# A change to a kernel

A Trainium2 kernel in raw Bass. Each change is traced through the code before it is run; then its result is given, and at the end why.

## The inputs

From the reference program:

~~~python
kernel_name = 'mk_macaron_d1_jaxref_r8_5de910'
_drawn_inputs = setup_inputs
def setup_inputs(seed: int=0):
    np.random.seed(seed)
    _w = jnp.asarray
    def _L0_attn_setup():
        import jax, jax.numpy as jnp
        import numpy as np
        BATCH, SEQ, D_MODEL, STATE_DIM = (8, 256, 128, 128)
        def _cayley_circulant_eigenvalues(a_params, n):
            half_n = n // 2
            a_full = jnp.zeros((n,), dtype=a_params.dtype)
            a_full = a_full.at[1:half_n].set(a_params[:half_n - 1])
            a_full = a_full.at[half_n + 1:].set(-a_params[:half_n - 1][::-1])
            omega = jnp.fft.fft(a_full).imag
            w2 = omega * omega
            denom = 1.0 + w2
            return ((1.0 - w2) / denom + 1j * (-2.0 * omega / denom)).astype(jnp.complex64)
        key = jax.random.key(seed)
        k1, k2, k3, k4 = jax.random.split(key, 4)
        u = jax.random.normal(k1, (BATCH, SEQ, D_MODEL), dtype=jnp.float32)
        a_params = jax.random.normal(k2, (STATE_DIM // 2,), dtype=jnp.float32) * 0.1
        B_w = jax.random.normal(k3, (STATE_DIM, D_MODEL), dtype=jnp.float32) / np.sqrt(D_MODEL).astype(np.float32)
        C_w = jax.random.normal(k4, (D_MODEL, STATE_DIM), dtype=jnp.float32) / np.sqrt(STATE_DIM).astype(np.float32)
        D = jnp.zeros((D_MODEL,), dtype=jnp.float32)
        return {'u': u, 'a_params': a_params, 'B_w': B_w, 'C_w': C_w, 'D': D}
    _L0_attn_in = _L0_attn_setup()
    def _L0_ffn_setup():
        import jax, jax.numpy as jnp
        import numpy as np
        B, S, D = (4, 256, 128)
        E = 8
        F = 512
        T = B * S
        CAP = 160
        key = jax.random.key(seed)
        k1, k2, k3, k4 = jax.random.split(key, 4)
        inputs = jax.random.normal(k1, (B, S, D), dtype=jnp.float32)
        gate_w = jax.random.normal(k2, (D, E), dtype=jnp.float32) / np.sqrt(D)
        w1 = jax.random.normal(k3, (E, D, F), dtype=jnp.float32) / np.sqrt(D)
        w2 = jax.random.normal(k4, (E, F, D), dtype=jnp.float32) / np.sqrt(F)
        return {'inputs': inputs, 'gate_w': gate_w, 'w1': w1, 'w2': w2}
    _L0_ffn_in = _L0_ffn_setup()
    _d = {'L0_attn_u': _L0_attn_in['u'], 'L0_attn_a_params': _L0_attn_in['a_params'], 'L0_attn_B_w': _L0_attn_in['B_w'], 'L0_attn_C_w': _L0_attn_in['C_w'], 'L0_attn_D': _L0_attn_in['D'], 'L0_ffn_gate_w': _L0_ffn_in['gate_w'], 'L0_ffn_w1': _L0_ffn_in['w1'], 'L0_ffn_w2': _L0_ffn_in['w2']}
    _x0 = _d['L0_attn_u']
    _d['L0_attn_u'] = jax.random.normal(jax.random.fold_in(jax.random.key(seed), 1), (8, 512, 128), dtype=_x0.dtype)
    del _x0
    return _d
def setup_inputs(seed=0):
    import zlib
    import numpy as np
    out = dict(_drawn_inputs(seed))
    spreads = {'L0_attn_D': (0.0, 0.8)}
    factors = {}
    for name, (base, spread) in spreads.items():
        noise = np.random.default_rng([zlib.crc32(name.encode()), seed]).standard_normal(out[name].shape)
        drawn = base * np.exp(spread * noise) if base else spread * noise
        out[name] = jnp.asarray(drawn.astype(out[name].dtype))
    for name, factor in factors.items():
        out[name] = (out[name] * factor).astype(out[name].dtype)
    return out
~~~

## The kernel

This version passes the check below. Parts that the changes do not touch are left out, as marked.

~~~python
import concourse.bass as bass
from concourse import mybir
from contextlib import ExitStack
def macaron_moe_ssm_kernel(nc, x_in, x_turned, a_params, b_w, c_w, c_w_turned, d_skip, gate_w, w1, w2,
                           const_center, const_first, const_early, const_late, out):
    F32, F16, BF16, I16, I32, U32 = (mybir.dt.float32, mybir.dt.float16, mybir.dt.bfloat16, mybir.dt.int16,
                                     mybir.dt.int32, mybir.dt.uint32)
    ALU, ACT, AX = mybir.AluOpType, mybir.ActivationFunctionType, mybir.AxisListType.X
    NB, SEQ, D = x_in.shape
    E, _, F = w1.shape
    P = 128
    T = NB * SEQ
    TB = SEQ // P
    NG = SEQ // TB
    PITCH = D + E
    NT = T // P
    CAP = 160
    SLOTS = E * CAP
    NS = SLOTS // P
    FC = F // P
    HC = FC // 2
    Q = 32
    SW = 64
    NSTRIP = SLOTS // SW
    PIECES = [[(0, NB)], [(0, 3), (3, 6), (6, NB)]]
    TURNED = [(0, 4), (4, NB)]
    HALF = NT // 2
    HS = NS // 2
    ROUTE_FROM = PIECES[1][0][1]
    RANKS = [2, 6]
    AHEAD = 4
    ROW_BANK = [3, 3, 3, 3, 2, 3, 2, 3, 2, 3]
    W1_BANK = [0, 1, 0, 1, 0, 1, 3, 3]
    SKIP = 2.0 * T
    EPS = 1e-5
    ctx = ExitStack()
    with ctx:
        def sb(name, shape, dt=F32):
            return ctx.enter_context(nc.sbuf_tensor(name, shape, dt))
        def sem(name):
            return ctx.enter_context(nc.semaphore(name))
        pair = [ctx.enter_context(nc.psum_tensor(f"pair{i}", [P, 1024], F32)) for i in range(4)]
# ... lines 43 to 48 left out
        def part(n):
            at[0] += n
            return ce[:, at[0] - n:at[0]]
# ... lines 52 to 66 left out
        eps = sb("eps", [P, 1])
# ... lines 68 to 106 left out
        xcT = sb("xcT", [P, SLOTS])
        gstat = sb("gstat", [P, NS, 6])
        gmv = sb("gmv", [P, NS, 2])
        gsd = sb("gsd", [P, NS])
        table_load = sb("table_load", [P, 2])
        grs = sb("grs", [P, NS])
        lg = sb("lg", [P, NS, E])
        lgx = sb("lgx", [P, NS])
        pe_ = sb("prob_e", [P, NS, E])
        psm = sb("prob_sum", [P, NS])
        prc = sb("prob_rc", [P, NS])
        gscale = sb("gscale", [P, NS])
        hT = sb("hT", [P, 2, FC, CAP])
        eoT = sb("eoT", [P, SLOTS])
        xnew = sb("xnew", [P, NS, D])
        om = sb("om", [P, 4])
        c1 = sb("c1", [P, TB + 1])
        s1 = sb("s1", [P, TB + 1])
        ct = sb("ct", [P, NG + 1])
        st = sb("st", [P, NG + 1])
        tmp = sb("tmp", [P, 2, NG // 2])
        xj = sb("xj", [P, TB, D])
        xj_part = sb("xj_part", [P, TB, D])
        vt = sb("vt", [P, TB, P])
        gg = sb("gg", [P, 2, PITCH])
        gt_part = sb("gt_part", [P, TB, PITCH])
        gt = sb("gt", [P, TB, PITCH])
# ... lines 134 to 136 left out
        lgs = sb("lgs", [P, NT, E])
        lgu = sb("lgu", [P, NT, E])
        lgy = sb("lgy", [P, NT, E])
        sstat = sb("sstat", [P, 2, TB, 6])
        smv = sb("smv", [P, NB, TB, 2])
        ssd = sb("ssd", [P, NB, TB])
        srs = sb("srs", [P, NB, TB])
        snb = sb("snb", [P, NB, TB])
        u = sb("u", [P, 3, TB, D])
# ... lines 146 to 152 left out
        x1_dram = nc.dram_tensor("x1_scratch", [T, D], F32, kind="Internal").ap()
        x_rows = x_in.rearrange("b s d -> (b s) d")
        out_rows = out.rearrange("b s d -> (b s) d")
        def tiles(rows, b):
            return rows[b * SEQ:(b + 1) * SEQ, :].rearrange("(p c) d -> p c d", c=TB)
        warm_set, eps_set, place_set, d_center = sem("warm_set"), sem("eps_set"), sem("place_set"), sem("d_center")
        d_first, d_early, d_late, d_gate, d_par, d_bw, d_cw, d_cwT, d_dsk = (
            sem(f"d_{n}") for n in ("first", "early", "late", "gate", "par", "bw", "cw", "cwT", "dsk"))
        d_w1 = [sem(f"d_w1_{i}") for i in range(E // 2)]
        d_w2 = [sem(f"d_w2_{i}") for i in range(2)]
        d_xt = [sem(f"d_xt{q}") for q in range(NB // 2)]
        d_x1 = [sem(f"d_x1_{b}") for b in range(NB)]
        d_fill = sem("d_fill")
        d_gather = [sem(f"d_gather{j}") for j in range(NS)]
        d_scatter = sem("d_scatter")
        d_out = sem("d_out")
        pool_set, pool_chain, dve_chain, rev_set = sem("pool_set"), sem("pool_chain"), sem("dve_chain"), sem("rev_set")
        gate_ps, gate_sb, omega_ps = sem("gate_ps"), sem("gate_sb"), sem("omega_ps")
        cg_ps, cg_sb, bh_ps, x0_sb, gh_ps, gg_sb = (sem(n) for n in ("cg_ps", "cg_sb", "bh_ps", "x0_sb", "gh_ps",
                                                                      "gg_sb"))
        xj_r, vt_ps, vt_sb, k_ps, k_sb, k0_sb, gate_parts, out_table = (
            sem(n) for n in ("xj_r", "vt_ps", "vt_sb", "k_ps", "k_sb", "k0_sb", "gate_parts", "out_table"))
        logits, act_chain = sem("logits"), sem("act_chain")
        lgT_ps, lgT_sb = sem("lgT_ps"), sem("lgT_sb")
        def piece(n, k):
            return n * len(PIECES[0]) + k
        def hot_parts(n, k):
            t0, t1 = (b * TB for b in PIECES[n][k])
            return [(t0, (t0 + t1) // 2), ((t0 + t1) // 2, t1)] if n == 0 else [(t0, t1)]
        def parts_before(n, k):
            return sum(len(hot_parts(m, j)) for m in range(2) for j in range(len(PIECES[m])) if (m, j) < (n, k))
        marked, ranked, rank_read, hot, placed, indexed = (sem(n) for n in ("marked", "ranked", "rank_read", "hot",
                                                                            "placed", "indexed"))
        w1c_ps, w1c_sb = sem("w1c_ps"), sem("w1c_sb")
        rated, slotT_ps, slotT_sb, slot_logits = (sem(n) for n in ("rated", "slotT_ps", "slotT_sb", "slot_logits"))
        gsd_r, lg_r, pe_r = (sem(n) for n in ("gsd_r", "lg_r", "pe_r"))
        h_ps, h_sb, eo_ps, eo_sb, row_ps, row_sb = (sem(n) for n in ("h_ps", "h_sb", "eo_ps", "eo_sb", "row_ps",
                                                                     "row_sb"))
        svar, ssd_r, snb_r, u_r = (sem(n) for n in ("svar", "ssd_r", "snb_r", "u_r"))
        uT_ps, uT_sb, v_ps, va_r, z_r = (sem(n) for n in ("uT_ps", "uT_sb", "v_ps", "va_r", "z_r"))
        zs_r, state_r, lag_ps, y_ps, y_read, x2_r = (sem(n) for n in ("zs_r", "state_r", "lag_ps", "y_ps", "y_read",
                                                                      "x2_r"))
        def y_pair(b):
            return pair[b % 2][:, :].rearrange("p (h c) -> p h c", h=2)
        def y_of(b):
            return y_pair(b)[:, :, E:E + 2 * PITCH].rearrange("p h (r c) -> p h r c", c=PITCH)
        def u_gates(b):
            both = pair[b % 2][:, :].rearrange("p (h c) -> p h c", h=2)
            return both[:, :, 0:2 * PITCH + 2 * E].rearrange("p h (k c) -> p h k c", c=E)[:, :, 0::2 * PITCH // E + 1, :]
        def experts_before(j):
            return -(-(j + 1) * P // CAP)
        def tiles_before(e):
            return -(-(e + 1) * CAP // P)
        def steps(text):
            return [(word[0], int(word[1])) for word in text.split()]
        pe_steps = steps("i0 x1 c6 i1 x2 c7 u0 i2 d0 i3 u1 i4 l0 l1 u2 l2 l3 l4 i5 d1 o0 i6 i7 u3 o1 i8 d2 i9 "
                         "l5 l6 l7 l8 l9 u4 o2 d3 u5 o3 d4 o4 u6 o5 d5 u7 o6 d6 o7 d7 o8 o9")
        dve_steps = steps("i0 p0 i1 p1 i2 p2 i3 p3 i4 d0 l0 i5 f0 i6 d1 o0 i7 i8 i9 o1 d2 l1 f1 "
                          "o2 d3 p4 o3 d4 p5 o4 o5 d5 o6 d6 o7 d7 o8 o9 p6")
        act_steps = steps("i0 c6 i1 c7 u0 i2 i3 u1 i4 u2 g0 i5 i6 e0 i7 u3 i8 i9 u4 g1 e1 u5 u6 u7")
        block = ctx.enter_context(nc.Block())
        @block.sync
        def _(sp):
            sp.dma_start(center[:, :], const_center).then_inc(d_center, 16)
            for q in range(NB // 2):
                two = slice(q * 2 * SEQ, (q + 1) * 2 * SEQ)
                sp.dma_start(xt[:, two], x_turned[:, two]).then_inc(d_xt[q], 16)
            sp.dma_start(ce[:, :], const_early).then_inc(d_early, 16)
            for i in range(E // 2):
                h = slice(2 * i, 2 * i + 2)
                sp.dma_start(w1s[:, h, :], w1[h].rearrange("e d f -> d e f")).then_inc(d_w1[i], 16)
            sp.dma_start(bw[:, :], b_w).then_inc(d_bw, 16)
            sp.dma_start(cw[:, :], c_w).then_inc(d_cw, 16)
            sp.dma_start(cwT[:, 0:D], c_w_turned).then_inc(d_cwT, 16)
            sp.dma_start(cl[:, :], const_late).then_inc(d_late, 16)
            for e in range(E):
                sp.dma_start(w2s[:, e, :, :], w2[e].rearrange("(c p) d -> p c d", p=P)).then_inc(d_w2[2 * e // E], 16)
            sp.dma_start(x1_dram, x_rows).then_inc(d_fill, 16)
            sp.wait_ge(d_fill, 16)
            sp.wait_ge(d_scatter, 16 * NS)
            for b in range(NB):
                sp.dma_start(x1[:, b * TB:(b + 1) * TB, :], tiles(x1_dram, b)).then_inc(d_x1[b], 16)
            for b in range(NB):
                sp.wait_ge(x2_r, b + 1)
                sp.dma_start(tiles(out_rows, b), x2[:, b * TB:(b + 1) * TB, :]).then_inc(d_out, 16)
            sp.wait_ge(d_out, 16 * NB)
            sp.wait_ge(d_scatter, 16 * NS * 2)
        @block.gpsimd
        def _(pool):
            links = [0]
            def link(ins):
                links[0] += 1
                ins.then_inc(pool_chain, 1)
                pool.wait_ge(pool_chain, links[0])
            nc.gpsimd.memset(eps[:, :], EPS).then_inc(eps_set, 1)
            for n in range(2):
                for mask in restart[n]:
                    link(nc.gpsimd.memset(mask[:, :, :], 1.0))
                    nc.gpsimd.memset(mask[:, :, 0:1], 0.0)
            pool.wait_ge(d_first, 16)
            nc.gpsimd.tensor_copy(rev_bf[:, :], rev).then_inc(rev_set, 1)
            nc.gpsimd.tensor_copy(ident_bf[:, :], ident)
            pool.wait_ge(d_early, 16)
            nc.gpsimd.tensor_copy(before_bf[:, :], before_p)
            nc.gpsimd.tensor_copy(after_bf[:, :], after_p).then_inc(pool_set, 1)
            nc.gpsimd.tensor_copy(strip_no[:, :, :], iota_strip.unsqueeze(2).broadcast_to([P, NSTRIP, NT]))
            nc.gpsimd.tensor_copy(token_half[:, :], token_code).then_inc(pool_set, 1)
            nc.gpsimd.memset(xg[:, :, :], 0.0).then_inc(pool_set, 1)
            pool.wait_ge(gate_sb, 1)
            nc.gpsimd.tensor_copy(eye_gate[:, 0:D], ident)
            nc.gpsimd.tensor_copy(eye_gate[:, D:PITCH], gate_c[:, 0:E])
            nc.gpsimd.tensor_copy(tab[:, 0:E], gate_c[:, 0:E])
            nc.gpsimd.tensor_copy(tab0[:, PITCH:PITCH + E], gate_c[:, 0:E]).then_inc(gate_parts, 1)
            def gather(n):
                pool.wait_ge(indexed, n + 1)
                pool.wait_ge(pool_set, 3)
                if n == 1:
                    pool.wait_ge(d_out, 16 * NB)
                    pool.wait_ge(row_sb, NS)
                for j in range(NS):
                    pool.indirect_dma_start(xg[:, j, :], None, (x_rows, out_rows)[n],
                                            bass.IndirectOffsetOnAxis(ap=tok[:, j:j + 1], axis=0),
                                            bounds_check=T - 1, oob_is_err=False).then_inc(d_gather[j], 16)
            def scatter(n):
                if n == 0:
                    pool.wait_ge(d_fill, 16)
                for j in range(NS):
                    pool.wait_ge(row_sb, n * NS + j + 1)
                    pool.indirect_dma_start((x1_dram, out_rows)[n],
                                            bass.IndirectOffsetOnAxis(ap=tok[:, j:j + 1], axis=0),
                                            xnew[:, j, :], None,
                                            bounds_check=T - 1, oob_is_err=False).then_inc(d_scatter, 16)
            gather(0)
            scatter(0)
            gather(1)
            scatter(1)
        @block.scalar
        def _(act):
            links = [0]
            def act_link(ins):
                links[0] += 1
                ins.then_inc(act_chain, 1)
                act.wait_ge(act_chain, links[0])
            act.dma_start(gate[:, :], gate_w).then_inc(d_gate, 16)
            act.dma_start(par[:, :], a_params.rearrange("(n o) -> n o", o=1)).then_inc(d_par, 16)
            act.dma_start(cf[:, :], const_first).then_inc(d_first, 16)
            act.dma_start(dsk[:, :], d_skip.rearrange("(n o) -> n o", o=1)).then_inc(d_dsk, 16)
            act.wait_ge(eps_set, 1)
            act_link(nc.scalar.activation(table_load[:, 0:1], eps[:, 0:1], ACT.Ln))
            nc.scalar.activation(table_load[:, 1:2], table_load[:, 0:1], ACT.Exp)
            for k, (b0, b1) in enumerate(TURNED):
                rows = (b1 - b0) * Q
                act.wait_ge(lgT_ps, k + 1)
                nc.scalar.copy(lgT[0:rows, k, :], bank[2 + k][0:rows, :]).then_inc(lgT_sb, 1)
            act.wait_ge(d_early, 16)
            nc.scalar.copy(place_no[:, :, :], iota_place.unsqueeze(2).broadcast_to([P, SW, NT])).then_inc(place_set, 1)
            def copy_w1(e):
                act.wait_ge(w1c_ps, e + 1)
                nc.scalar.copy(w1s[:, e, :], bank[W1_BANK[e]][:, :]).then_inc(w1c_sb, 1)
            for e in range(AHEAD):
                copy_w1(e)
            act.wait_ge(cg_ps, 1)
            nc.scalar.copy(cwT[:, D:D + E], bank[4][:, 0:E]).then_inc(cg_sb, 1)
            act.wait_ge(bh_ps, 1)
            nc.scalar.copy(xj[:, 0, :], bank[6][:, 0:D]).then_inc(x0_sb, 1)
            act.wait_ge(gh_ps, 1)
            nc.scalar.copy(gg[:, :, :], bank[4][:, 0:2 * PITCH].rearrange("p (k c) -> p k c", k=2)).then_inc(gg_sb, 1)
            for e in range(AHEAD, E - 2):
                copy_w1(e)
            def slots(n):
                def slot_in(j):
                    act.wait_ge(slotT_ps, n * NS + j + 1)
                    nc.scalar.copy(xcT[:, j * P:(j + 1) * P],
                                   bank[j % 2][:, 0:P]).then_inc(slotT_sb, 1)
                def relu(e):
                    for half in range(2):
                        act.wait_ge(h_ps, n * 2 * E + 2 * e + half + 1)
                        if e >= 2:
                            act.wait_ge(eo_ps, n * E + e - 1)
                        nc.scalar.activation(hT[:, e % 2, half * HC:(half + 1) * HC, :],
                                             bank[4 + half][:, 0:HC * CAP]
                                             .rearrange("p (c s) -> p c s", c=HC), ACT.Relu).then_inc(h_sb, 1)
                for kind, i in act_steps:
                    if kind == "i":
                        slot_in(i)
                    elif kind == "c":
                        if n == 0:
                            copy_w1(i)
                    elif kind == "g":
                        js = slice(i * HS, (i + 1) * HS)
                        act.wait_ge(rated, n * NS + (i + 1) * HS)
                        act_link(nc.scalar.activation(gsd[:, js], gmv[:, js, 1], ACT.Ln, bias=eps[:, 0:1]))
                        nc.scalar.activation(grs[:, js], gsd[:, js], ACT.Exp, scale=-0.5).then_inc(gsd_r, 1)
                    elif kind == "e":
                        js = slice(i * HS, (i + 1) * HS)
                        act.wait_ge(lg_r, 2 * n + i + 1)
                        nc.scalar.activation(pe_[:, js, :], lg[:, js, :], ACT.Exp).then_inc(pe_r, 1)
                    else:
                        relu(i)
            slots(0)
            act.wait_ge(vt_ps, 1)
            nc.scalar.copy(vt[:, :, :], bank[5][:, :].rearrange("p (j f) -> p j f", j=TB)).then_inc(vt_sb, 1)
            act.wait_ge(k_ps, 1)
            nc.scalar.copy(tab[:, E + PITCH:E + 2 * PITCH], bank[4][:, PITCH:2 * PITCH])
            nc.scalar.copy(tab[:, E + 2 * PITCH:E + 4 * PITCH], bank[6][:, 0:2 * PITCH]).then_inc(k_sb, 1)
            def copy_uT(b):
                act.wait_ge(uT_ps, b + 1)
                if b >= 2:
                    act.wait_ge(lag_ps, b - 1)
                nc.scalar.copy(uT[:, b % 2, :], bank[4][:, :]).then_inc(uT_sb, 1)
            def deviation(b):
                act.wait_ge(svar, b + 1)
                act_link(nc.scalar.activation(ssd[:, b, :], smv[:, b, :, 1], ACT.Ln, bias=eps[:, 0:1]))
                nc.scalar.activation(srs[:, b, :], ssd[:, b, :], ACT.Exp, scale=-0.5).then_inc(ssd_r, 1)
            def normalise(b):
                act.wait_ge(snb_r, b + 1)
                if b >= 3:
                    act.wait_ge(uT_ps, b - 2)
                for c in range(TB):
                    ins = nc.scalar.activation(u[:, b % 3, c, :], x1[:, b * TB + c, :], ACT.Identity,
                                               bias=snb[:, b, c:c + 1], scale=srs[:, b, c:c + 1])
                ins.then_inc(u_r, 1)
            def copy_gates(b):
                act.wait_ge(y_ps, b + 1)
                if b < NB - 1:
                    act.wait_ge(x2_r, b + 1)
                nc.scalar.copy(lgu[:, b * TB:(b + 1) * TB, :].rearrange("p (h r) e -> p h r e", h=2), u_gates(b))
                nc.scalar.copy(lgy[:, b * TB:(b + 1) * TB, :].rearrange("p (h r) e -> p h r e", h=2),
                               y_of(b)[:, :, :, D:PITCH]).then_inc(y_read, 1)
            deviation(0)
# ... lines 383 to 391 left out
                    normalise(i + 2)
                if i >= 1:
                    copy_gates(i - 1)
                if i + 3 < NB:
                    deviation(i + 3)
            copy_gates(NB - 1)
            slots(1)
        @block.vector
        def _(dve):
            links = [0]
            def link(ins):
                links[0] += 1
                ins.then_inc(dve_chain, 1)
                dve.wait_ge(dve_chain, links[0])
            V = nc.vector
            V.memset(ones_bf[:, :], 1.0)
# ... lines 408 to 410 left out
            V.tensor_copy(gate_c[:, 0:E], bank[5][:, 0:E]).then_inc(gate_sb, 1)
            def powers(c, s, first, last):
                for level in range(first, last):
                    m = 1 << level
                    V.tensor_scalar(tmp[:, 0, 0:m], s[:, 1:m + 1], s[:, m:m + 1], None, ALU.mult)
                    link(V.tensor_scalar(tmp[:, 1, 0:m], c[:, 1:m + 1], s[:, m:m + 1], None, ALU.mult))
                    V.scalar_tensor_tensor(c[:, m + 1:2 * m + 1], c[:, 1:m + 1], c[:, m:m + 1], tmp[:, 0, 0:m],
                                           ALU.mult, ALU.subtract)
                    link(V.scalar_tensor_tensor(s[:, m + 1:2 * m + 1], s[:, 1:m + 1], c[:, m:m + 1],
                                                tmp[:, 1, 0:m], ALU.mult, ALU.add))
            def eigenvalues():
                dve.wait_ge(omega_ps, 1)
                link(V.tensor_copy(om[:, 0:1], bank[5][:, E:E + 1]))
                link(V.tensor_tensor(om[:, 1:2], om[:, 0:1], om[:, 0:1], ALU.mult))
                link(V.tensor_scalar(om[:, 2:3], om[:, 1:2], 1.0, None, ALU.add))
                link(V.reciprocal(om[:, 3:4], om[:, 2:3]))
                link(V.tensor_scalar(om[:, 2:3], om[:, 1:2], -1.0, 1.0, ALU.mult, ALU.add))
                V.tensor_tensor(c1[:, 1:2], om[:, 2:3], om[:, 3:4], ALU.mult)
                link(V.scalar_tensor_tensor(s1[:, 1:2], om[:, 0:1], -2.0, om[:, 3:4], ALU.mult, ALU.mult))
                V.memset(ct[:, 0:1], 1.0)
                V.memset(st[:, 0:1], 0.0)
                powers(c1, s1, 0, 2)
                V.tensor_copy(ct[:, 1:2], c1[:, TB:TB + 1])
                V.tensor_copy(st[0:P // 2, 1:2], s1[0:P // 2, TB:TB + 1])
                link(V.tensor_scalar(st[P // 2:P, 1:2], s1[P // 2:P, TB:TB + 1], -1.0, None, ALU.mult))
            def lagged_inputs():
                dve.wait_ge(x0_sb, 1)
                for k in range(1, TB):
                    ins = V.tensor_scalar(xj_part[:, k, :], bank[6][:, D:2 * D], s1[:, k:k + 1], None, ALU.mult)
                link(ins)
                for k in range(1, TB):
                    ins = V.scalar_tensor_tensor(xj[:, k, :], bank[6][:, 0:D], c1[:, k:k + 1], xj_part[:, k, :],
                                                 ALU.mult, ALU.subtract)
                ins.then_inc(xj_r, 1)
            def outward_tables():
                dve.wait_ge(gate_parts, 1)
                dve.wait_ge(d_dsk, 16)
                dve.wait_ge(k_sb, 1)
                link(V.scalar_tensor_tensor(tab[:, E:E + PITCH], eye_gate[:, :], dsk[:, 0:1], bank[4][:, 0:PITCH],
                                            ALU.mult, ALU.add))
                V.tensor_copy(tab0[:, 0:PITCH], tab[:, E:E + PITCH]).then_inc(k0_sb, 1)
                dve.wait_ge(gg_sb, 1)
                for k in range(TB - 1):
                    back = TB - 1 - k
                    ins = V.tensor_scalar(gt_part[:, k, :], gg[:, 1, :], s1[:, back:back + 1], None, ALU.mult)
                link(ins)
                for k in range(TB - 1):
                    back = TB - 1 - k
                    V.scalar_tensor_tensor(gt[:, k, :], gg[:, 0, :], c1[:, back:back + 1], gt_part[:, k, :],
                                           ALU.mult, ALU.subtract)
                ins = V.tensor_copy(gt[:, TB - 1, :], gg[:, 0, :])
                ins.then_inc(out_table, 1)
            def rate(logits_in, t0, wd):
                ts = slice(t0, t0 + wd)
                def by_batch(a):
                    return a.rearrange("p (b c) e -> p b c e", c=TB)
                link(V.reduce_max(top[:, ts].rearrange("p (b c) -> p b c", c=TB), logits_in, axis=AX))
                return V.tensor_tensor(by_batch(is_top[:, ts, :]), logits_in,
                                       by_batch(top[:, ts].unsqueeze(2).broadcast_to([P, wd, E])), ALU.is_equal)
            def choose(n, k, t0, wd):
                first = PIECES[n][k][0] * TB
                ts = slice(t0, t0 + wd)
                link(V.tensor_tensor(key[:, ts, :], is_top[:, ts, :],
                                     rev_bf[:, :].unsqueeze(1).broadcast_to([P, wd, E]), ALU.mult))
                link(V.reduce_max(top_key[:, ts], key[:, ts, :], axis=AX))
                return V.tensor_tensor(chosen[n][k][:, :, t0 - first:t0 - first + wd].rearrange("p e t -> p t e"),
                                       key[:, ts, :], top_key[:, ts].unsqueeze(2).broadcast_to([P, wd, E]), ALU.is_equal)
            def mark(n, k, parts=(True, True)):
                b0, b1 = PIECES[n][k]
                if n == 0:
                    for g, (g0, g1_) in enumerate(TURNED):
                        dve.wait_ge(logits, 1 + g)
                        nb = g1_ - g0
                        turned = bank[2 + g][:, 0:TB * nb * Q].rearrange("p (c b q) -> p b c q", b=nb, q=Q)
                        ins = rate(turned[:, :, :, 0:E], g0 * TB, nb * TB)
                        link(ins)
                        ins = choose(n, k, g0 * TB, nb * TB)
                    link(ins)
                else:
                    wd = (b1 - b0) * TB
                    if parts[0]:
                        dve.wait_ge(y_read, b1)
                        ts = slice(b0 * TB, b1 * TB)
                        link(V.tensor_tensor(lgy[:, ts, :], lgy[:, ts, :],
                                             srs[:, b0:b1, :].rearrange("p b r -> p (b r)").unsqueeze(2)
                                             .broadcast_to([P, wd, E]), ALU.mult))
                        link(V.tensor_tensor(lgs[:, ts, :], lgy[:, ts, :], lgu[:, ts, :], ALU.add))
                        link(rate(lgs[:, b0 * TB:b1 * TB, :].rearrange("p (b c) e -> p b c e", c=TB), b0 * TB, wd))
                    if not parts[1]:
                        return
                    link(choose(n, k, b0 * TB, wd))
                count_up(n, k)
            def count_up(n, k):
                V.tensor_tensor_scan(counted[n][k][:, :, :].rearrange("p e t -> p (e t)"),
                                     restart[n][k][:, :, :].rearrange("p e t -> p (e t)"),
                                     chosen[n][k][:, :, :].rearrange("p e t -> p (e t)"), 0.0,
                                     ALU.mult, ALU.add).then_inc(marked, 1)
            def make_hot(n, k, parts=(True, True)):
                b0, b1 = PIECES[n][k]
                wd = (b1 - b0) * TB
                ts = slice(b0 * TB, b1 * TB)
                if parts[0]:
# ... lines 513 to 516 left out
                    rank = bank[RANKS[n]][:, 0:wd * E].rearrange("p (e t) -> p e t", e=E)
                    V.tensor_tensor(own_count[:, :, ts], rank, chosen[n][k][:, :, :], ALU.mult).then_inc(rank_read, 1)
                    dve.wait_ge(rank_read, piece(n, k) + 1)
                    link(V.reduce_sum(count[:, ts], own_count[:, :, ts].rearrange("p e t -> p t e"), axis=AX))
# ... lines 521 to 538 left out
            def index(n):
                dve.wait_ge(placed, n + 1)
                link(V.tensor_copy(code_odd[:, :], bank[7][SW:2 * SW, 0:NSTRIP]))
                link(V.tensor_tensor(code_all[:, :], bank[7][0:SW, 0:NSTRIP], code_odd[:, :], ALU.add))
                code = code_all[:, :]
                V.tensor_scalar(unfilled[:, :], code, 0.0, SKIP / (HALF * P), ALU.is_equal, ALU.mult)
                link(V.tensor_scalar(below[:, :], code, -1.0, -1.0, ALU.mult, ALU.add))
                V.scalar_tensor_tensor(tok_low[:, :], code, -1.0, below[:, :], ALU.add, ALU.max)
                link(V.scalar_tensor_tensor(tok_high[:, :], code, 0.0, unfilled[:, :], ALU.is_lt, ALU.add))
                if n == 1:
                    dve.wait_ge(d_scatter, 16 * NS)
                for r in range(P // SW):
                    ins = V.scalar_tensor_tensor(tok[r * SW:(r + 1) * SW, :], tok_high[:, r::P // SW], float(HALF * P),
                                                 tok_low[:, r::P // SW], ALU.mult, ALU.add)
                ins.then_inc(indexed, 1)
            def slots(n):
                def slot_in(j):
                    dve.wait_ge(d_gather[j], 16 * (n + 1))
                    link(V.bn_stats(gstat[:, j, :], xg[:, j, :]))
                    V.bn_aggr(gmv[:, j, :], gstat[:, j, :]).then_inc(rated, 1)
                def half_prob(i):
                    js = slice(i * HS, (i + 1) * HS)
                    dve.wait_ge(gsd_r, 2 * n + i + 1)
                    dve.wait_ge(slot_logits, 2 * n + i + 1)
                    link(V.tensor_tensor(lg[:, js, :], bank[2][:, i * HS * E:(i + 1) * HS * E]
                                         .rearrange("p (t e) -> p t e", e=E),
                                         grs[:, js].unsqueeze(2).broadcast_to([P, HS, E]), ALU.mult))
                    link(V.reduce_max(lgx[:, js], lg[:, js, :], axis=AX))
                    V.tensor_tensor(lg[:, js, :], lg[:, js, :], lgx[:, js].unsqueeze(2).broadcast_to([P, HS, E]),
                                    ALU.subtract).then_inc(lg_r, 1)
                def half_prob_end(i):
                    js = slice(i * HS, (i + 1) * HS)
                    dve.wait_ge(pe_r, 2 * n + i + 1)
                    link(V.reduce_sum(psm[:, js], pe_[:, js, :], axis=AX))
                    link(V.reciprocal(prc[:, js], psm[:, js]))
                    link(V.scalar_tensor_tensor(gscale[:, js], grs[:, js], 0.5, prc[:, js], ALU.mult, ALU.mult))
                for kind, i in dve_steps:
                    if kind == "i":
                        slot_in(i)
                    elif kind == "l":
                        half_prob(i)
                    elif kind == "d":
                        dve.wait_ge(eo_ps, n * E + i + 1)
                        V.tensor_copy(eoT[:, i * CAP:(i + 1) * CAP], bank[6 + i % 2][:, 0:CAP]).then_inc(eo_sb, 1)
                    elif kind == "f":
                        half_prob_end(i)
                    elif kind == "p":
                        if n == 0:
                            powers(ct, st, i, i + 1)
                            if i + 1 == NG.bit_length() - 1:
                                V.memset(z[:, 0:1], 0.0)
                    else:
                        dve.wait_ge(row_ps, n * NS + i + 1)
                        V.scalar_tensor_tensor(xnew[:, i, :], bank[ROW_BANK[i]][:, 0:P],
                                               gscale[:, i:i + 1], xg[:, i, :], ALU.mult, ALU.add).then_inc(row_sb, 1)
            V.memset(c1[:, 0:1], 1.0)
            V.memset(s1[:, 0:1], 0.0)
            eigenvalues()
            dve.wait_ge(rev_set, 1)
            mark(0, 0)
            make_hot(0, 0)
            index(0)
            lagged_inputs()
            slots(0)
            outward_tables()
            def stats(b):
                dve.wait_ge(d_x1[b], 16)
                for c in range(TB):
                    ins = V.bn_stats(sstat[:, b % 2, c, :], x1[:, b * TB + c, :])
                link(ins)
                for c in range(TB):
                    ins = V.bn_aggr(smv[:, b, c, :], sstat[:, b % 2, c, :])
                ins.then_inc(svar, 1)
            def shift(b):
                dve.wait_ge(svar, b + 1)
                dve.wait_ge(ssd_r, b + 1)
                V.scalar_tensor_tensor(snb[:, b, :], smv[:, b, :, 0], -1.0, srs[:, b, :],
                                       ALU.mult, ALU.mult).then_inc(snb_r, 1)
            def halves():
                for h in range(2):
                    yield (slice((1 - h) * P // 2, (2 - h) * P // 2), slice(h * P // 2, (h + 1) * P // 2))
            def turn_back(b):
                dve.wait_ge(v_ps, b + 1)
                V.tensor_tensor(va[:, :], bank[5][:, 0:NG], ct[:, 0:NG], ALU.mult)
                for src, dst in halves():
                    ins = V.tensor_tensor(vb[dst, :], bank[5][src, 0:NG], st[src, 0:NG], ALU.mult)
                ins.then_inc(va_r, 1)
            def carry(b):
                dve.wait_ge(va_r, b + 1)
                V.tensor_tensor_scan(z[:, 1:NG + 1], va[:, :], vb[:, :], 0.0, ALU.add, ALU.subtract).then_inc(z_r, 1)
                dve.wait_ge(z_r, b + 1)
                for src, dst in halves():
                    V.tensor_tensor(zs[dst, :], z[src, 0:NG], st[src, 0:NG], ALU.mult)
                V.tensor_tensor(zc[:, :], z[:, 0:NG], ct[:, 0:NG], ALU.mult).then_inc(zs_r, 1)
            def turn_forth(b):
                dve.wait_ge(zs_r, b + 1)
                if b >= 2:
                    dve.wait_ge(y_ps, b - 1)
                V.tensor_tensor(state[:, b % 2, :], zc[:, :], zs[:, :], ALU.add).then_inc(state_r, 1)
            def add_back(b):
                dve.wait_ge(y_ps, b + 1)
                if b == NB - 1:
                    dve.wait_ge(y_read, NB)
                V.tensor_tensor(x2[:, b * TB:(b + 1) * TB, :].rearrange("p (h r) d -> p h r d", h=2), y_of(b)[:, :, :, 0:D],
                                x1[:, b * TB:(b + 1) * TB, :].rearrange("p (h r) d -> p h r d", h=2),
                                ALU.add).then_inc(x2_r, 1)
            stats(0)
            shift(0)
# ... lines 647 to 675 left out
        def _(pe):
            M = nc.tensor.matmul
            def keep_warm(n, to=4):
                for _ in range(n):
                    M(bank[to][:, :], ones_bf[:, :], warm_in[:, :], start=True, stop=True)
# ... lines 681 to 687 left out
            def omega():
                pe.wait_ge(d_first, 16)
                pe.wait_ge(d_par, 16)
                M(bank[5][:, E:E + 1], sines[0:P // 2, :], par[:, :], start=True, stop=True).then_inc(omega_ps, 1)
            def gate_turned(k):
                for j, b in enumerate(range(*TURNED[k])):
                    pe.wait_ge(d_xt[b // 2], 16)
                    ins = M(bank[2 + k][j * Q:(j + 1) * Q, :], gate_c[:, :], xt[:, b * SEQ:(b + 1) * SEQ],
                            start=True, stop=True)
                ins.then_inc(lgT_ps, 1)
            def turn_logits(k):
                rows = (TURNED[k][1] - TURNED[k][0]) * Q
                pe.wait_ge(lgT_sb, k + 1)
                for c in range(TB):
                    ins = nc.tensor.transpose(bank[2 + k][:, c * rows:(c + 1) * rows],
                                              lgT[0:rows, k, :].rearrange("q (p c) -> q c p", c=TB)[:, c, :],
                                              ident[0:rows, 0:rows])
                ins.then_inc(logits, 1)
            def center_w1(e0, e1):
                for e in range(e0, e1):
                    if e % 2 == 0:
# ... lines 709 to 740 left out
            def slots(n):
                for kind, i in pe_steps:
                    if kind == "x":
                        if n == 1:
                            keep_warm(i)
                    elif kind == "c":
                        if n == 0:
                            center_w1(i, i + 1)
                    elif kind == "i":
                        pe.wait_ge(d_gather[i], 16 * (n + 1))
                        if i >= 2:
                            pe.wait_ge(slotT_sb, n * NS + i - 1)
                        elif n == 0:
                            pe.wait_ge(w1c_sb, E - 3 + i)
                        nc.tensor.transpose(bank[i % 2][:, 0:P], xg[:, i, :], ident)\
                            .then_inc(slotT_ps, 1)
                    elif kind == "l":
                        pe.wait_ge(slotT_sb, n * NS + i + 1)
                        pe.wait_ge(indexed, n + 1)
                        ins = M(bank[2][:, i * E:(i + 1) * E], xcT[:, i * P:(i + 1) * P], gate_c[:, 0:E],
                                start=True, stop=True)
                        if i % HS == HS - 1:
                            ins.then_inc(slot_logits, 1)
                    elif kind == "u":
                        pe.wait_ge(slotT_sb, n * NS + tiles_before(i))
                        for half in range(2):
                            if i >= 1:
                                pe.wait_ge(h_sb, n * 2 * E + 2 * (i - 1) + half + 1)
                            for c in range(HC):
                                ch = half * HC + c
                                ins = M(bank[4 + half][:, c * CAP:(c + 1) * CAP],
                                        w1s[:, i, ch * P:(ch + 1) * P], xcT[:, i * CAP:(i + 1) * CAP],
                                        start=True, stop=True)
                            ins.then_inc(h_ps, 1)
                    elif kind == "d":
                        if n == 0 and i % (E // 2) == 0:
                            pe.wait_ge(d_w2[i // (E // 2)], 16 * (E // 2))
                        pe.wait_ge(h_sb, n * 2 * E + 2 * i + 2)
                        if i >= 2:
                            pe.wait_ge(eo_sb, n * E + i - 1)
                        for c in range(FC):
                            ins = M(bank[6 + i % 2][:, 0:CAP], w2s[:, i, c, :], hT[:, i % 2, c, :],
                                    start=(c == 0), stop=(c == FC - 1))
                        ins.then_inc(eo_ps, 1)
                    else:
                        pe.wait_ge(eo_sb, n * E + min(E, experts_before(i)))
                        if i == 0 and n == 0:
                            pe.wait_ge(w1c_sb, E)
                        if ROW_BANK[i] == 2:
                            pe.wait_ge(lg_r, 2 * n + 2)
                        if ROW_BANK[i] in ROW_BANK[0:i]:
                            pe.wait_ge(row_sb, n * NS + max(j for j in range(i) if ROW_BANK[j] == ROW_BANK[i]) + 1)
                        nc.tensor.transpose(bank[ROW_BANK[i]][:, 0:P], eoT[:, i * P:(i + 1) * P], ident)\
                            .then_inc(row_ps, 1)
# ... lines 795 to 818 left out
            def turn_u(b):
                pe.wait_ge(u_r, b + 1)
                if b >= 1:
                    pe.wait_ge(uT_sb, b)
                for c in range(TB):
                    ins = nc.tensor.transpose(bank[4][:, c * P:(c + 1) * P], u[:, b % 3, c, :], ident)
                ins.then_inc(uT_ps, 1)
            def group_sums(b):
                pe.wait_ge(uT_sb, b + 1)
                if b >= 1:
                    pe.wait_ge(va_r, b)
                for c in range(TB):
                    ins = M(bank[5][:, 0:NG], vt[:, TB - 1 - c, :],
                            uT[:, b % 2, c * P:(c + 1) * P], start=(c == 0), stop=(c == TB - 1))
                ins.then_inc(v_ps, 1)
# ... lines 834 to 893 left out
def shape_constants(np, P, E, SW, NSTRIP, NT):
# ... lines 895 to 900 left out
    TB = 4
# ... lines 902 to 904 left out
    first = np.concatenate([eye, sines, np.tile(E - np.arange(E), (P, 1))], axis=1)
    early = np.concatenate([
        (n[:, None] < n[None, :]).astype(float), (n[:, None] > n[None, :]).astype(float),
        np.tile(np.arange(SW), (P, 1)), np.tile(np.arange(NSTRIP), (P, 1)), token_code], axis=1)
# ... lines 909 to 917 left out
    return tuple(a.astype(np.float32) for a in (eye - 1.0 / P, first, early, late))
def kernel(**inputs):
# ... lines 920 to 922 left out
    ins = {n: np.ascontiguousarray(inputs[n]) for n in (
        "L0_attn_u", "L0_attn_a_params", "L0_attn_B_w", "L0_attn_C_w", "L0_attn_D", "L0_ffn_gate_w", "L0_ffn_w1", "L0_ffn_w2")}
# ... lines 925 to 933 left out
    args = [nc.dram_tensor(n, a.shape, mybir.dt.from_np(a.dtype), kind="ExternalInput").ap()
            for n, a in arrays.items()]
    out = nc.dram_tensor("out", shape, mybir.dt.float32, kind="ExternalOutput").ap()
# ... lines 937 to 940 left out
~~~

## The check

Each version is built for the chip and then run in the instruction-level simulator with its race detector on. The run must end, and the outputs must be finite and agree with the reference within bounds. A version can fail by a data race, a semaphore race, a deadlock, NaN or inf, wrong values, a read of memory that it has not written, or a refusal by the build. The simulator fills memory that was never written with NaN and refuses most reads of bytes that still belong to an earlier tile.

## Change 1, to the kernel above

~~~diff
--- before.py
+++ after.py
@@ -110,6 +110,8 @@
         gsd = sb("gsd", [P, NS])
         table_load = sb("table_load", [P, 2])
         grs = sb("grs", [P, NS])
+        grs_part = sb("grs_part", [P, NS])
+        grs_bits = sb("grs_bits", [P, NS], I32)
         lg = sb("lg", [P, NS, E])
         lgx = sb("lgx", [P, NS])
         pe_ = sb("prob_e", [P, NS, E])
@@ -122,9 +124,10 @@
         om = sb("om", [P, 4])
         c1 = sb("c1", [P, TB + 1])
         s1 = sb("s1", [P, TB + 1])
-        ct = sb("ct", [P, NG + 1])
-        st = sb("st", [P, NG + 1])
-        tmp = sb("tmp", [P, 2, NG // 2])
+        turns = sb("turns", [P, 2, NG + 1])
+        ct, st = turns[:, 0, :], turns[:, 1, :]
+        tmp = sb("tmp", [P, 2, TB // 2])
+        turn_part = sb("turn_part", [P, 2, 2, NG // 2])
         xj = sb("xj", [P, TB, D])
         xj_part = sb("xj_part", [P, TB, D])
         vt = sb("vt", [P, TB, P])
@@ -172,7 +175,7 @@
                                                                       "gg_sb"))
         xj_r, vt_ps, vt_sb, k_ps, k_sb, k0_sb, gate_parts, out_table = (
             sem(n) for n in ("xj_r", "vt_ps", "vt_sb", "k_ps", "k_sb", "k0_sb", "gate_parts", "out_table"))
-        logits, act_chain = sem("logits"), sem("act_chain")
+        logits, turn_r, turns_r = sem("logits"), sem("turn_r"), sem("turns_r")
         lgT_ps, lgT_sb = sem("lgT_ps"), sem("lgT_sb")
         def piece(n, k):
             return n * len(PIECES[0]) + k
@@ -185,7 +188,7 @@
                                                                             "placed", "indexed"))
         w1c_ps, w1c_sb = sem("w1c_ps"), sem("w1c_sb")
         rated, slotT_ps, slotT_sb, slot_logits = (sem(n) for n in ("rated", "slotT_ps", "slotT_sb", "slot_logits"))
-        gsd_r, lg_r, pe_r = (sem(n) for n in ("gsd_r", "lg_r", "pe_r"))
+        lg_r, pe_r = (sem(n) for n in ("lg_r", "pe_r"))
         h_ps, h_sb, eo_ps, eo_sb, row_ps, row_sb = (sem(n) for n in ("h_ps", "h_sb", "eo_ps", "eo_sb", "row_ps",
                                                                      "row_sb"))
         svar, ssd_r, snb_r, u_r = (sem(n) for n in ("svar", "ssd_r", "snb_r", "u_r"))
@@ -207,9 +210,9 @@
             return [(word[0], int(word[1])) for word in text.split()]
         pe_steps = steps("i0 x1 c6 i1 x2 c7 u0 i2 d0 i3 u1 i4 l0 l1 u2 l2 l3 l4 i5 d1 o0 i6 i7 u3 o1 i8 d2 i9 "
                          "l5 l6 l7 l8 l9 u4 o2 d3 u5 o3 d4 o4 u6 o5 d5 u7 o6 d6 o7 d7 o8 o9")
-        dve_steps = steps("i0 p0 i1 p1 i2 p2 i3 p3 i4 d0 l0 i5 f0 i6 d1 o0 i7 i8 i9 o1 d2 l1 f1 "
-                          "o2 d3 p4 o3 d4 p5 o4 o5 d5 o6 d6 o7 d7 o8 o9 p6")
-        act_steps = steps("i0 c6 i1 c7 u0 i2 i3 u1 i4 u2 g0 i5 i6 e0 i7 u3 i8 i9 u4 g1 e1 u5 u6 u7")
+        dve_steps = steps("i0 i1 i2 i3 i4 d0 r0 l0 i5 f0 i6 d1 o0 i7 i8 i9 r1 o1 d2 l1 f1 "
+                          "o2 d3 o3 d4 o4 o5 d5 o6 d6 o7 d7 o8 o9")
+        act_steps = steps("i0 c6 i1 c7 u0 i2 i3 u1 i4 u2 i5 i6 e0 i7 u3 i8 i9 u4 e1 u5 u6 u7")
         block = ctx.enter_context(nc.Block())
         @block.sync
         def _(sp):
@@ -263,6 +266,16 @@
             nc.gpsimd.tensor_copy(eye_gate[:, D:PITCH], gate_c[:, 0:E])
             nc.gpsimd.tensor_copy(tab[:, 0:E], gate_c[:, 0:E])
             nc.gpsimd.tensor_copy(tab0[:, PITCH:PITCH + E], gate_c[:, 0:E]).then_inc(gate_parts, 1)
+            pool.wait_ge(turn_r, 1)
+            G = nc.gpsimd
+            for level in range(NG.bit_length() - 1):
+                m = 1 << level
+                G.tensor_scalar(turn_part[:, 0, :, 0:m], turns[:, :, 1:m + 1], st[:, m:m + 1], None, ALU.mult)
+                link(G.tensor_scalar(turn_part[:, 1, :, 0:m], turns[:, :, 1:m + 1], ct[:, m:m + 1], None, ALU.mult))
+                G.tensor_tensor(ct[:, m + 1:2 * m + 1], turn_part[:, 1, 0, 0:m], turn_part[:, 0, 1, 0:m], ALU.subtract)
+                link(G.tensor_tensor(st[:, m + 1:2 * m + 1], turn_part[:, 1, 1, 0:m], turn_part[:, 0, 0, 0:m],
+                                     ALU.add))
+            G.memset(z[:, 0:1], 0.0).then_inc(turns_r, 1)
             def gather(n):
                 pool.wait_ge(indexed, n + 1)
                 pool.wait_ge(pool_set, 3)
@@ -288,18 +301,12 @@
             scatter(1)
         @block.scalar
         def _(act):
-            links = [0]
-            def act_link(ins):
-                links[0] += 1
-                ins.then_inc(act_chain, 1)
-                act.wait_ge(act_chain, links[0])
             act.dma_start(gate[:, :], gate_w).then_inc(d_gate, 16)
             act.dma_start(par[:, :], a_params.rearrange("(n o) -> n o", o=1)).then_inc(d_par, 16)
             act.dma_start(cf[:, :], const_first).then_inc(d_first, 16)
             act.dma_start(dsk[:, :], d_skip.rearrange("(n o) -> n o", o=1)).then_inc(d_dsk, 16)
             act.wait_ge(eps_set, 1)
-            act_link(nc.scalar.activation(table_load[:, 0:1], eps[:, 0:1], ACT.Ln))
-            nc.scalar.activation(table_load[:, 1:2], table_load[:, 0:1], ACT.Exp)
+            nc.scalar.activation(table_load[:, 0:1], eps[:, 0:1], ACT.Exp)
             for k, (b0, b1) in enumerate(TURNED):
                 rows = (b1 - b0) * Q
                 act.wait_ge(lgT_ps, k + 1)
@@ -338,11 +345,6 @@
                     elif kind == "c":
                         if n == 0:
                             copy_w1(i)
-                    elif kind == "g":
-                        js = slice(i * HS, (i + 1) * HS)
-                        act.wait_ge(rated, n * NS + (i + 1) * HS)
-                        act_link(nc.scalar.activation(gsd[:, js], gmv[:, js, 1], ACT.Ln, bias=eps[:, 0:1]))
-                        nc.scalar.activation(grs[:, js], gsd[:, js], ACT.Exp, scale=-0.5).then_inc(gsd_r, 1)
                     elif kind == "e":
                         js = slice(i * HS, (i + 1) * HS)
                         act.wait_ge(lg_r, 2 * n + i + 1)
@@ -350,6 +352,7 @@
                     else:
                         relu(i)
             slots(0)
+            nc.scalar.activation(table_load[:, 1:2], eps[:, 0:1], ACT.Sqrt)
             act.wait_ge(vt_ps, 1)
             nc.scalar.copy(vt[:, :, :], bank[5][:, :].rearrange("p (j f) -> p j f", j=TB)).then_inc(vt_sb, 1)
             act.wait_ge(k_ps, 1)
@@ -362,8 +365,7 @@
                 nc.scalar.copy(uT[:, b % 2, :], bank[4][:, :]).then_inc(uT_sb, 1)
             def deviation(b):
                 act.wait_ge(svar, b + 1)
-                act_link(nc.scalar.activation(ssd[:, b, :], smv[:, b, :, 1], ACT.Ln, bias=eps[:, 0:1]))
-                nc.scalar.activation(srs[:, b, :], ssd[:, b, :], ACT.Exp, scale=-0.5).then_inc(ssd_r, 1)
+                nc.scalar.activation(ssd[:, b, :], smv[:, b, :, 1], ACT.Sqrt, bias=eps[:, 0:1]).then_inc(ssd_r, 1)
             def normalise(b):
                 act.wait_ge(snb_r, b + 1)
                 if b >= 3:
@@ -395,6 +397,7 @@
                 if i + 3 < NB:
                     deviation(i + 3)
             copy_gates(NB - 1)
+            nc.scalar.activation(table_load[:, 0:1], eps[:, 0:1], ACT.Exp)
             slots(1)
         @block.vector
         def _(dve):
@@ -432,7 +435,7 @@
                 powers(c1, s1, 0, 2)
                 V.tensor_copy(ct[:, 1:2], c1[:, TB:TB + 1])
                 V.tensor_copy(st[0:P // 2, 1:2], s1[0:P // 2, TB:TB + 1])
-                link(V.tensor_scalar(st[P // 2:P, 1:2], s1[P // 2:P, TB:TB + 1], -1.0, None, ALU.mult))
+                V.tensor_scalar(st[P // 2:P, 1:2], s1[P // 2:P, TB:TB + 1], -1.0, None, ALU.mult).then_inc(turn_r, 1)
             def lagged_inputs():
                 dve.wait_ge(x0_sb, 1)
                 for k in range(1, TB):
@@ -491,8 +494,8 @@
                     if parts[0]:
                         dve.wait_ge(y_read, b1)
                         ts = slice(b0 * TB, b1 * TB)
-                        link(V.tensor_tensor(lgy[:, ts, :], lgy[:, ts, :],
-                                             srs[:, b0:b1, :].rearrange("p b r -> p (b r)").unsqueeze(2)
+                        link(V.tensor_tensor(lgu[:, ts, :], lgu[:, ts, :],
+                                             ssd[:, b0:b1, :].rearrange("p b r -> p (b r)").unsqueeze(2)
                                              .broadcast_to([P, wd, E]), ALU.mult))
                         link(V.tensor_tensor(lgs[:, ts, :], lgy[:, ts, :], lgu[:, ts, :], ALU.add))
                         link(rate(lgs[:, b0 * TB:b1 * TB, :].rearrange("p (b c) e -> p b c e", c=TB), b0 * TB, wd))
@@ -556,9 +559,18 @@
                     dve.wait_ge(d_gather[j], 16 * (n + 1))
                     link(V.bn_stats(gstat[:, j, :], xg[:, j, :]))
                     V.bn_aggr(gmv[:, j, :], gstat[:, j, :]).then_inc(rated, 1)
+                def rsqrt(i):
+                    js = slice(i * HS, (i + 1) * HS)
+                    y, v, a = grs[:, js], gsd[:, js], grs_part[:, js]
+                    link(V.tensor_scalar(v, gmv[:, js, 1], EPS, None, ALU.add))
+                    link(V.tensor_scalar(grs_bits[:, js], v.bitcast(I32), 1, None, ALU.logical_shift_right))
+                    link(V.tensor_scalar(y.bitcast(I32), grs_bits[:, js], -1.0, float(0x5f3759df), ALU.mult, ALU.add))
+                    for _ in range(3):
+                        link(V.tensor_tensor(a, y, y, ALU.mult))
+                        link(V.scalar_tensor_tensor(a, a, -0.5, v, ALU.mult, ALU.mult))
+                        link(V.scalar_tensor_tensor(y, a, 1.5, y, ALU.add, ALU.mult))
                 def half_prob(i):
                     js = slice(i * HS, (i + 1) * HS)
-                    dve.wait_ge(gsd_r, 2 * n + i + 1)
                     dve.wait_ge(slot_logits, 2 * n + i + 1)
                     link(V.tensor_tensor(lg[:, js, :], bank[2][:, i * HS * E:(i + 1) * HS * E]
                                          .rearrange("p (t e) -> p t e", e=E),
@@ -575,6 +587,8 @@
                 for kind, i in dve_steps:
                     if kind == "i":
                         slot_in(i)
+                    elif kind == "r":
+                        rsqrt(i)
                     elif kind == "l":
                         half_prob(i)
                     elif kind == "d":
@@ -582,11 +596,6 @@
                         V.tensor_copy(eoT[:, i * CAP:(i + 1) * CAP], bank[6 + i % 2][:, 0:CAP]).then_inc(eo_sb, 1)
                     elif kind == "f":
                         half_prob_end(i)
-                    elif kind == "p":
-                        if n == 0:
-                            powers(ct, st, i, i + 1)
-                            if i + 1 == NG.bit_length() - 1:
-                                V.memset(z[:, 0:1], 0.0)
                     else:
                         dve.wait_ge(row_ps, n * NS + i + 1)
                         V.scalar_tensor_tensor(xnew[:, i, :], bank[ROW_BANK[i]][:, 0:P],
@@ -600,6 +609,7 @@
             index(0)
             lagged_inputs()
             slots(0)
+            dve.wait_ge(turns_r, 1)
             outward_tables()
             def stats(b):
                 dve.wait_ge(d_x1[b], 16)
@@ -612,6 +622,7 @@
             def shift(b):
                 dve.wait_ge(svar, b + 1)
                 dve.wait_ge(ssd_r, b + 1)
+                link(V.reciprocal(srs[:, b, :], ssd[:, b, :]))
                 V.scalar_tensor_tensor(snb[:, b, :], smv[:, b, :, 0], -1.0, srs[:, b, :],
                                        ALU.mult, ALU.mult).then_inc(snb_r, 1)
             def halves():
~~~

### Trace

1. Hunks in order.
 - New buffers `grs_part` and `grs_bits` (I32), each [P, 10].
 - `ct` and `st` become halves of `turns`; `tmp` shrinks to TB // 2 = 2 columns; `turn_part` is new.
 - Semaphores: `act_chain` and `gsd_r` go; `turn_r` and `turns_r` come.
 - Steps: p0..p6 leave `dve_steps`, r0 and r1 enter it; g0 and g1 leave `act_steps`.
 - Pool computes the power tables and zeroes `z[:, 0:1]`.
 - Scalar: the Ln/Exp pairs go, `deviation` becomes one Sqrt, and table preloads are added.
 - Vector: `eigenvalues` signals `turn_r`; `mark` scales `lgu` by `ssd`; `rsqrt` is new; `half_prob` loses its `gsd_r` wait; `turns_r` is awaited; `shift` takes a reciprocal into `srs`.

2. `tmp` with 2 columns: `powers` is now called only as `powers(c1, s1, 0, 2)`, levels 0 and 1, m = 1 and 2. It writes `tmp[:, 0, 0:2]` and `tmp[:, 1, 0:2]` at most, which fits.

3. Pool tables. NG = SEQ // TB = 512 // 4 = 128, so `NG.bit_length() - 1` is 7 and m runs 1, 2, 4, ..., 64. At m = 1 the reads are `turns[:, :, 1:2]` and the writes are column 2. At m = 8 columns 1..8 give 9..16. At m = 64 columns 1..64 give 65..128, and column 128 exists in NG + 1 = 129. `turn_part` needs 64 columns and has NG // 2 = 64.
 The formulas: `turn_part[0]` holds (c, s) times s_m, `turn_part[1]` holds (c, s) times c_m. New c = c·c_m − s·s_m, new s = s·c_m + c·s_m. These agree with the removed `powers`.

4. Is each Pool level ordered? The second product is linked, and the first precedes it on the same queue. The sums follow the link, and the second sum is linked before the next level. The Trainium skill warns that Q7 cores are not ordered against each other, but here each core reads only its own partitions, since every operand covers the same 128 rows. All operands are SBUF, which Pool may access.

5. Are `ct[:, 1:2]` and both halves of `st[:, 1:2]` ready when Pool starts? `turn_r` rides on the last of the three Vector writes, and Pool runs `pool.wait_ge(turn_r, 1)`. Vector is strict FIFO, so the earlier copies are behind that increment. `turn_r` needs `omega_ps`, which depends on DMAs and PE; Pool's earlier `gate_sb` wait does not depend on anything after it. No cycle shows: gathers are issued later on Pool, but they only serve later work.

6. Reading the tables: `dve.wait_ge(turns_r, 1)` precedes `outward_tables`, `turn_back` and `carry`. The memset of `z` carries the increment, and the level-6 sums were already awaited by `link`. Closed by that wait.

7. Scalar side. Who now writes `srs`? `link(V.reciprocal(srs[:, b, :], ssd[:, b, :]))` after waiting `ssd_r` at b + 1. `normalise` waits `snb_r`, issued after that link. `grs` moves to Vector, and Exp in step "e" waits `lg_r` as before. The Sqrt takes variance plus eps, so it is positive.

8. `mark(1, k)`: formerly lgy·srs + lgu; now lgy + lgu·ssd, the same multiplied by a positive standard deviation. Its argmax is unchanged up to rounding. `ssd` was awaited on Vector through `ssd_r` in `shift`, before `y_read` could reach b1.

9. `rsqrt` arithmetic: v = variance + 1e-5; the bits are shifted by 1, negated and added to 0x5f3759df in fp32, losing some low bits. That only spoils the seed slightly. Three rounds of a = −0.5·y²·v, y = (a + 1.5)·y bring it near fp32 accuracy. Each statement inside is linked. The int32 view is 4 bytes wide, so the bitcast fits.

10. What went with the removed "g" block? It held `act.wait_ge(rated, n * NS + (i + 1) * HS)`, with HS = 5. Another removed wait, `dve.wait_ge(gsd_r, ...)`, guarded `grs`, now covered by links. Is `rated` awaited anywhere now? The producer remains `V.bn_aggr(gmv[:, j, :], gstat[:, j, :]).then_inc(rated, 1)`, but no printed line waits for it.

11. Does another line order `gmv` for `rsqrt`? Around r1 the sequence is "i8 i9 r1". Trip i9 with n = 0: wait `d_gather[9]` at 16, `link(bn_stats)` for column 9, then `bn_aggr` writes `gmv[:, 9, :]` and raises `rated` to 10. The next Vector instruction is `link(V.tensor_scalar(v, gmv[:, js, 1], EPS, None, ALU.add))` with js = 5:10, reading `gmv[:, 9, 1]`. Its link waits after the read, not before. The link on `bn_stats` 9 covers columns 5..8 only, since those aggregates precede it.

12. Can Vector queue order replace the wait? The Trainium skill states that the Vector pipeline flush does not make a same-engine read-after-write safe, and that a short statistic read by the next op came back stale without a semaphore. The adjacent `bn_aggr` and `tensor_scalar` are such a pair.

13. For r0 the order is "i4 d0 r0". `d0` waits `eo_ps` at n·8 + 1, a PE result that does not depend on `bn_aggr` 4, and the copy is not linked. On a chip one intervening op removed the staleness, but no semaphore orders `gmv[:, 4, 1]` there either. The same pairs recur with n = 1.

14. Other places: `rated` being raised without a waiter hurts nothing by itself. Space growth is about 1 KiB per partition. Lines of `center_w1`, `read_out` and others are left out, and nothing above rests on them.

15. Ranking: the unordered read of `gmv` is present on every schedule, first at r0 for column 4 and plainly at r1 for column 9. With data possibly still intact, the race detector is what should report it, before any value comparison. The forecast is a data race on `gmv`, between `bn_aggr` and the first `tensor_scalar` of `rsqrt`.

Verdict before the run: it fails with a data race (chance of passing: 6 in 100).

### Result

The version failed with a data race.

~~~text
RaceCondition: Single-core race (core 0)
READ(gmv) without proper synchronization with prior op WRITE(gmv) which is DVE instruction #72, but this READ is only synchronized with DVE instructions through #71.
Prior Instruction I-740 : DVE BNStatsAggregate wait:S[dve_chain]>=35 out=[dt.float32@gmv_set+8:[[20, 128], [1, 2]]] in=[dt.float32@gstat_set+24:[[60, 128], [1, 6]]]  update:S[rated]++1
Current Instruction I-743 : DVE TensorScalarPtr out=[dt.float32@gsd_set:[[10, 128], [1, 5]]] in=[dt.float32@gmv_set+1:[[20, 128], [2, 5]], 0.00001] op0=AluOpType.add reverse0=False op1=AluOpType.bypass reverse1=False apply_transpose=False is_tensor_scalar_addr=False is_scalar_tensor_tensor=False is_tensor_tensor_scan=False negate_second_output=False  update:S[dve_chain]++1
~~~

## Trying a fix

Steps 11 and 13 found this at r0: `gmv_set+8` is column 4, written by DVE #72 with `rated`; I-743 reads columns 0 to 4 from `gmv_set+1`, covered only through #71. `rsqrt` needs the dropped `rated` count, 5 then 10 per round, which also cures r1.

~~~diff
--- before.py
+++ after.py
@@ -563,4 +563,5 @@
                     js = slice(i * HS, (i + 1) * HS)
                     y, v, a = grs[:, js], gsd[:, js], grs_part[:, js]
+                    dve.wait_ge(rated, n * NS + (i + 1) * HS)
                     link(V.tensor_scalar(v, gmv[:, js, 1], EPS, None, ALU.add))
                     link(V.tensor_scalar(grs_bits[:, js], v.bitcast(I32), 1, None, ALU.logical_shift_right))
~~~

Each `bn_aggr` raises `rated` once, so the counts 5, 10, 15 and 20 are reached by instructions already queued ahead of r0 and r1 on Vector. No deadlock arises, and later increments come after the wait. Inside `rsqrt` every step is linked. What remains is a fault the first one hid: the Pool tables, the integer seed, or rounding that moves an expert choice in `mark`. None shows in the printed lines, so a pass is likely. Chance of passing: 88 in 100.

The patched version passed the check.

The pass confirms the cause: in the simulator, the one wait clears the reported pair and its repeats at r1 and in the second round, though the patched version was not run on a chip. It cures the fault with the order that the read needs and gives up no part of the change. The counts are cumulative, 5, 10, 15 and 20, as the forecast lists them. Of the two steps that the try names for r0, only step 13 treats r0; step 11 treats r1. The printed lines show no other place to mend.

## Why change 1 failed

The rule is on the Trainium skill's Vector engine page: the Vector pipeline flush does not make a same-engine read-after-write safe, and AWS's compiler treats one as needing a semaphore. Before the change the reader was Scalar, and `act.wait_ge(rated, n * NS + (i + 1) * HS)` protected it. On a chip, that page's measurement found one intervening op enough, and the copy of d0 lies between the pair at r0. At "i9 r1" nothing lies between, so harm to a chip there is likely; not run.

The trace in hindsight. The forecast was right, and steps 10 to 13 decided it. Step 14 is false: "Space growth is about 1 KiB per partition". Recounted, `grs_part` and `grs_bits` add 80 bytes, `turn_part` adds 1024, `tmp` falls from 512 to 16, and `turns` equals the old `ct` and `st`: 608 bytes before padding. The pass of the patched version settles in the simulator the doubts over the Pool tables, `ssd` scaling and the iterated reciprocal root. Step 14's "nothing above rests on them" is also too wide: step 5 needs the call of `omega`, and step 8 the calls of `shift` for b >= 1 and the lines that raise `y_ps`, none of them printed. Steps 10 to 12 rest on printed lines. Step 13 also needs the left-out body of `center_w1`, which runs ahead of d0 on PE in the first round; the message settles that point for the reported pair.

To carry over. When a computation moves onto the engine that produces its input, list the waits of the removed block and check that a wait ahead of the new reader still covers the producer. On Vector that may be a wait for the producer's own increment or for that of a later Vector compute instruction; queue order alone does not replace it.
